# A change to a kernel

A Trainium2 kernel in raw Bass. Each change is traced through the code before it is run; then its result is given, and at the end why.

## The inputs

From the reference program:

~~~python
kernel_name = 'mk_decoder_preln_d1_seqx_r8_259a26'
~~~

The reference program's inputs, by name, type and shape:

~~~text
x: float32 [32, 64, 256]
ctx_2048: float32 [32, 64, 256]
L0_attn_Wq: float32 [256, 256]
L0_attn_Wk: float32 [256, 256]
L0_attn_Wv: float32 [256, 256]
L0_attn_Wo: float32 [256, 256]
L0_xattn_Wq: float32 [256, 256]
L0_xattn_bq: float32 [256]
L0_xattn_Wkv: float32 [256, 512]
L0_xattn_bkv: float32 [512]
L0_xattn_Wp: float32 [256, 256]
L0_xattn_bp: float32 [256]
L0_ffn_gate: float32 [8, 256]
L0_ffn_expert_bias: float32 [8]
L0_ffn_w1: float32 [8, 128, 256]
L0_ffn_w2: float32 [8, 256, 128]
L0_ffn_w3: float32 [8, 128, 256]
L0_ffn_shared_w1: float32 [128, 256]
L0_ffn_shared_w2: float32 [256, 128]
L0_ffn_shared_w3: float32 [128, 256]
~~~

## The kernel

This version passes the check below. Parts that the changes do not touch are left out, as marked.

~~~python
from contextlib import ExitStack
import numpy as np
import concourse.bass as bass
from concourse import mybir
F32 = mybir.dt.float32
BF16 = mybir.dt.bfloat16
F16 = mybir.dt.float16
U16 = mybir.dt.uint16
ALU = mybir.AluOpType
ACT = mybir.ActivationFunctionType
AX = mybir.AxisListType
P = 128
D = 256
C = D // P
H = 16
HD = D // H
G = 4
E = 8
EG = 4
F = 128
NTOK = 32 * 64
T = NTOK // P
SEQ = 64
KEYS = 512
HALF = NTOK // 2
RING = 4
LAG = 4
EPS = 1e-5
LN255 = float(np.log(255.0))
MAGIC = 1.5 * 2.0 ** 23
FLOOR = 1e-8
UNIT = 2.0 ** -24
class Tile:
    def __init__(self, idx):
        self.idx, self.par = idx, idx % 2
    def __add__(self, n):
        return Tile(self.idx + n)
    def starts(self):
        return self.idx == 0
    def exists(self):
        return 0 <= self.idx < T
    def count(self, n, extra=0):
        return self.idx * n + extra
    def due(self, n, extra=0):
        return self.idx * n + extra if self.idx * n + extra > 0 else None
    def pairs(self, n, extra=0):
        return self.idx // 2 * n + extra
def over_tiles(body):
    for t in range(T + 2):
        body(Tile(t))
def layer_kernel(nc, a):
    with ExitStack() as ctx:
        def sb(name, shape, dt=F32):
            return ctx.enter_context(nc.sbuf_tensor(name, shape, dt))
        def sem(name):
            return ctx.enter_context(nc.semaphore(name))
# ... lines 57 to 90 left out
        def beside_zeros(buf, i, h):
            j = h // G % 2
            return buf[:, i, G * (h // (2 * G)) + h % G, j:j + 2, :].rearrange("p a d -> p (a d)")
# ... lines 94 to 114 left out
        mean_var = sb("mean_var", [P, 3, 2])
        var_eps = sb("var_eps", [P, 3])
        rstd = sb("rstd", [P, 3])
        shift = sb("shift", [P, 3])
        normed = sb("normed", [P, 3, D])
        normed_t = sb("normed_t", [P, 3, C, P])
        qk = sb("qk", [P, 2 * H, HD])
        qk_sin = sb("qk_sin", [P, 2 * H, HD])
        qk_rot = sb("qk_rot", [P, 2 * H, HD])
        v_tok = sb("v_tok", [P, H, HD])
        product = sb("product", [P, 2, G, H, HD])
        folded = sb("folded", [P, 2, G, H, HD // 2])
        hs = sb("hs", [P, H, H])
        hs_max = sb("hs_max", [P, H])
        hs_exp = sb("hs_exp", [P, H, H])
        hs_sum = sb("hs_sum", [P, H])
        hs_inv = sb("hs_inv", [P, H])
        ho = sb("ho", [P, H, HD])
        ho_n = sb("ho_n", [P, H, HD])
# ... lines 134 to 157 left out
        ps_score = ctx.enter_context(nc.psum_tensor("ps_score", [P, 2, 2, KEYS], F32))
        ps_pv = ctx.enter_context(nc.psum_tensor("ps_pv", [P, 512], F32))
        bank = {n: ctx.enter_context(nc.psum_tensor(f"ps_{n}", [P, 512], F32)) for n in (5, 6, 7)}
# ... lines 161 to 197 left out
        qkv_kept = sem("qkv_kept")
        rope_done = sem("rope_done")
        multiplied = sem("multiplied")
        fold_done = sem("fold_done")
# ... lines 202 to 239 left out
        settled = sem("settled")
        def heads(ap):
            return ap.rearrange("p (h d) -> p h d", h=H)
        def over(ap, n):
            return ap.unsqueeze(2).to_broadcast([P, ap.shape[1], n])
        block = ctx.enter_context(nc.Block())
        @block.sync
        def _(sp):
            def load_x(t):
                if (due := (t + -1).due(1)) is not None:
                    sp.wait_ge(one_done, due)
                    sp.sem_inc(settled, 1)
                sp.dma_start(x_in[:, t.par, :], a["x"][bass.ds(t.idx, 1)].rearrange("o p d -> (o p) d")
                             ).then_inc(x_loaded[t.par], 16)
            load_x(Tile(0))
            for buf, name in ((ident, "ident"), (w_qkv, "w_qkv"), (rope_cos, "rope_cos"), (rope_sin, "rope_sin")):
                sp.dma_start(buf[:], a[name]).then_inc(qkv_loaded, 16)
            for buf, name in ((w_kv, "w_kv"), (b_k, "b_k"), (b_v, "b_v")):
                sp.dma_start(buf[:], a[name]).then_inc(kv_loaded, 16)
            for q in range(T // 4):
                sp.dma_start(cond_t[:, :, KEYS * q:KEYS * q + KEYS], a["cond_t"][q]).then_inc(cond_loaded[q], 16)
            for buf, name in ((w_o, "w_o"), (w_xq, "w_xq"), (b_xq, "b_xq"), (w_p, "w_p"),
                              (b_p, "b_p"), (w_gate, "w_gate"), (b_expert, "b_expert"),
                              (earlier, "earlier"), (w_s1, "w_s1"), (w_s3, "w_s3"),
                              (w_s2, "w_s2")):
                sp.dma_start(buf[:], a[name]).then_inc(w_loaded, 16)
            load_x(Tile(1))
            for n, name in enumerate(("w_1", "w_3", "w_2")):
                if n > 0:
                    sp.wait_ge(stage_cast, n)
                sp.dma_start(w_stage, a[name]).then_inc(stage_loaded, 16)
            def store(t):
                sp.wait_ge(out_done, t.count(1, 1))
                sp.sem_inc(settled, 1)
                sp.dma_start(a["out"][bass.ds(t.idx, 1)].rearrange("o p d -> (o p) d"), x_out[:]
                             ).then_inc(stored, 16)
            def body(t):
                for h in range(H):
                    if h == 9 and (t + 3).exists():
                        load_x(t + 3)
                    if t.starts() and h == 2:
                        sp.wait_ge(stage_cast, 3)
                    if t.exists():
                        sp.wait_ge(prob_ready, t.count(H, h + 1))
                        sp.sem_inc(settled, 1)
                        if (due := t.due(H, h - RING + 1)) is not None:
                            sp.wait_ge(pv_done, due)
                            sp.sem_inc(settled, 1)
                        sp.dma_start_transpose(prob_t[:, h % RING], prob[:, h % RING, :]
                                               ).then_inc(prob_turned[h % RING], 16)
                    if h == 4 and (t + -2).exists():
                        store(t + -2)
            load_x(Tile(2))
            sp.wait_ge(v_turned, T // 4)
            over_tiles(body)
            sp.wait_ge(stored, 16 * T)
        @block.gpsimd
        def _(pool):
# ... lines 298 to 301 left out
            def ln_scale(kind, t):
                pool.wait_ge(ln_stat[kind], t.count(2, 2))
                pool.sem_inc(settled, 1)
                if (due := t.due(1)) is not None:
                    pool.wait_ge(ln_done[kind], due)
                    pool.sem_inc(settled, 1)
                pool.tensor_scalar(var_eps[:, kind:kind + 1], mean_var[:, kind, 1:2], EPS, None, ALU.add
                    ).then_inc(ln_scaled[kind], 1)
                pool.wait_ge(ln_scaled[kind], t.count(3, 1))
                pool.sem_inc(settled, 1)
                pool.tensor_tensor(rstd[:, kind:kind + 1], var_eps[:, kind:kind + 1], minus_half[:],
                                   ALU.pow).then_inc(ln_scaled[kind], 1)
                pool.wait_ge(ln_scaled[kind], t.count(3, 2))
                pool.sem_inc(settled, 1)
                pool.tensor_scalar(shift[:, kind:kind + 1], mean_var[:, kind, 0:1],
                                   rstd[:, kind:kind + 1], -1.0, ALU.mult, ALU.mult
                    ).then_inc(ln_scaled[kind], 1)
            def add_bias(t):
                pool.wait_ge(ln_done[1], t.count(1, 1))
                pool.sem_inc(settled, 1)
                pool.tensor_tensor(x_one[:, t.par, :], x_one[:, t.par, :], b_p[:], ALU.add).then_inc(bias_added, 1)
            def shift_scores(t):
                pool.wait_ge(hs_shift, t.count(2, 1))
                pool.sem_inc(settled, 1)
                pool.tensor_tensor(hs[:], hs[:], over(hs_max[:], H), ALU.subtract).then_inc(hs_shift, 1)
            def norm_ho(t):
                pool.wait_ge(reduced, t.count(8, 8))
                pool.sem_inc(settled, 1)
                pool.wait_ge(hs_summed, t.count(2, 2))
                pool.sem_inc(settled, 1)
                if (due := t.due(1)) is not None:
                    pool.wait_ge(ho_turned, due)
                    pool.sem_inc(settled, 1)
                pool.tensor_tensor(ho_n[:], ho[:], over(hs_inv[:], HD), ALU.mult).then_inc(ho_done, 1)
            def spread_sums(t):
                pool.wait_ge(sum_inverted, t.count(1, 1))
                pool.sem_inc(settled, 1)
                if (due := t.due(1)) is not None:
                    pool.wait_ge(sum_turned, due)
                    pool.sem_inc(settled, 1)
                for c in range(C):
                    of = sum_inv[:, 2 * G * c:2 * G * c + 2 * G].rearrange("p (j g) -> p g j", j=2)
                    pool.tensor_copy(sum_wide[:, P * c:P * c + P].rearrange("p (g j d) -> p g j d", g=G, j=2),
                                     of.unsqueeze(3).to_broadcast([P, G, 2, HD])).then_inc(sum_spread, 1)
            def choose(t):
                pool.wait_ge(gate_scored, t.count(2, 2))
                pool.sem_inc(settled, 1)
                for i in range(2):
                    if (due := t.due(EG)) is not None:
                        pool.wait_ge(routed_done[i], due)
                        pool.sem_inc(settled, 1)
                sig, biased, rank = gate[:, 1, :], gate[:, 2, :], gate[:, 3, :]
                mine = biased.unsqueeze(2).to_broadcast([P, E, E])
                others = biased.unsqueeze(1).to_broadcast([P, E, E])
                pool.tensor_tensor(biased, sig, b_expert[:], ALU.add).then_inc(gate_chain, 1)
                pool.wait_ge(gate_chain, t.count(11, 1))
                pool.sem_inc(settled, 1)
                pool.tensor_tensor(ahead[:], others, mine, ALU.subtract).then_inc(gate_chain, 1)
                pool.wait_ge(gate_chain, t.count(11, 2))
                pool.sem_inc(settled, 1)
                pool.tensor_scalar(ties[:], ahead[:], 0.0, None, ALU.is_equal).then_inc(gate_chain, 1)
                pool.tensor_scalar(beats[:], ahead[:], 0.0, None, ALU.is_gt).then_inc(gate_chain, 1)
                pool.wait_ge(gate_chain, t.count(11, 4))
                pool.sem_inc(settled, 1)
                pool.tensor_tensor(ties[:], ties[:], earlier[:], ALU.mult).then_inc(gate_chain, 1)
                pool.wait_ge(gate_chain, t.count(11, 5))
                pool.sem_inc(settled, 1)
                pool.tensor_tensor(beats[:], beats[:], ties[:], ALU.add).then_inc(gate_chain, 1)
                pool.wait_ge(gate_chain, t.count(11, 6))
                pool.sem_inc(settled, 1)
                pool.tensor_tensor(ties[:, :, 0:4], beats[:, :, 0:4], beats[:, :, 4:8], ALU.add
                    ).then_inc(gate_chain, 1)
                pool.wait_ge(gate_chain, t.count(11, 7))
                pool.sem_inc(settled, 1)
                pool.tensor_tensor(ties[:, :, 4:6], ties[:, :, 0:2], ties[:, :, 2:4], ALU.add
                    ).then_inc(gate_chain, 1)
                pool.wait_ge(gate_chain, t.count(11, 8))
                pool.sem_inc(settled, 1)
                pool.tensor_tensor(rank, ties[:, :, 4], ties[:, :, 5], ALU.add).then_inc(gate_chain, 1)
                pool.wait_ge(gate_chain, t.count(11, 9))
                pool.sem_inc(settled, 1)
                pool.tensor_scalar(rank, rank, 2.0, None, ALU.is_lt).then_inc(gate_chain, 1)
                pool.wait_ge(gate_chain, t.count(11, 10))
                pool.sem_inc(settled, 1)
                pool.tensor_tensor(routed_gate[:], rank, sig, ALU.mult).then_inc(gate_chain, 1)
            def rope(t):
                pool.wait_ge(qkv_kept, t.count(2, 1))
                pool.sem_inc(settled, 1)
                if (due := t.due(8)) is not None:
                    pool.wait_ge(multiplied, due)
                    pool.sem_inc(settled, 1)
                sw, out = qk[:].rearrange("p h (i j) -> p h i j", j=2), qk_sin[:].rearrange("p h (i j) -> p h i j", j=2)
                sn = rope_sin[:].rearrange("p (i j) -> p i j", j=2).unsqueeze(1).to_broadcast([P, 2 * H, HD // 2, 2])
                for j in range(2):
                    pool.tensor_tensor(out[:, :, :, j], sw[:, :, :, 1 - j], sn[:, :, :, j], ALU.mult
                        ).then_inc(rope_done, 1)
                pool.tensor_tensor(qk_rot[:], qk[:], rope_cos[:].unsqueeze(1).to_broadcast([P, 2 * H, HD]),
                                   ALU.mult).then_inc(rope_done, 1)
                pool.wait_ge(rope_done, t.count(4, 3))
                pool.sem_inc(settled, 1)
                pool.tensor_tensor(qk_rot[:], qk_rot[:], qk_sin[:], ALU.add).then_inc(rope_done, 1)
            def folds(i):
                return 2 * i if i < G else G + i
            def fold(i, t, a_, b_):
                r = i % 2
                if (due := t.due(12, folds(i - 1))) is not None:
                    pool.wait_ge(fold_done, due)
                    pool.sem_inc(settled, 1)
                pool.tensor_tensor(product[:, r], a_, b_, ALU.mult).then_inc(multiplied, 1)
                pool.wait_ge(multiplied, t.count(8, i + 1))
                pool.sem_inc(settled, 1)
                if (due := t.due(8, i - 1)) is not None:
                    pool.wait_ge(reduced, due)
                    pool.sem_inc(settled, 1)
                pool.tensor_tensor(folded[:, r], product[:, r, :, :, 0:HD // 2], product[:, r, :, :, HD // 2:HD],
                                   ALU.add).then_inc(fold_done, 1)
                if i < G:
                    pool.wait_ge(fold_done, t.count(12, 2 * i + 1))
                    pool.sem_inc(settled, 1)
                    pool.tensor_tensor(folded[:, r, :, :, 0:HD // 4], folded[:, r, :, :, 0:HD // 4],
                                       folded[:, r, :, :, HD // 4:HD // 2], ALU.add).then_inc(fold_done, 1)
            def score_products(j, t):
                if j == 0:
                    pool.wait_ge(rope_done, t.count(4, 4))
                    pool.sem_inc(settled, 1)
                q = qk_rot[:, 0:H, :].rearrange("p (g j) d -> p g j d", g=G)[:, :, j, :]
                k = qk_rot[:, H:2 * H, :]
                fold(j, t, q.unsqueeze(2).to_broadcast([P, G, H, HD]),
                     k.unsqueeze(1).to_broadcast([P, G, H, HD]))
            def value_products(j, t):
                if j == 0:
                    pool.wait_ge(hs_exped, t.count(1, 1))
                    pool.sem_inc(settled, 1)
                    pool.wait_ge(qkv_kept, t.count(2, 2))
                    pool.sem_inc(settled, 1)
                pr = hs_exp[:, G * j:G * j + G, :]
                v = v_tok[:].rearrange("p t d -> p d t")
                fold(G + j, t, pr.unsqueeze(2).to_broadcast([P, G, HD, H]),
                     v.unsqueeze(1).to_broadcast([P, G, HD, H]))
            def body(t):
                a, n, m = t + 2, t + 1, t + -1
                for h in range(H):
                    if a.exists() and h == 0 and not t.starts():
                        ln_scale(0, a)
                    if n.exists() and h in (0, 1):
                        value_products(h + 2, n)
                    if n.exists() and h == (6 if t.starts() else 2):
                        norm_ho(n)
                    if m.exists() and h == 2:
                        spread_sums(m)
                    if a.exists() and h == 3:
                        rope(a)
                    if m.exists() and h == 4:
                        ln_scale(2, m)
                    if a.exists() and 5 <= h < 9:
                        score_products(h - 5, a)
                    if m.exists() and h == 7:
                        choose(m)
                    if n.exists():
                        if h == (7 if t.starts() else 6):
                            ln_scale(1, n)
                        if h == 9:
                            add_bias(n)
                    if a.exists() and h == 13:
                        shift_scores(a)
                    if a.exists() and h >= 14:
                        value_products(h - 14, a)
            first, second = Tile(0), Tile(1)
            ln_scale(0, first)
            pool.wait_ge(qkv_loaded, 16 * 4)
            rope(first)
            for j in range(G):
                score_products(j, first)
            shift_scores(first)
            for j in range(G):
                value_products(j, first)
                if j == 1:
                    ln_scale(0, second)
            norm_ho(first)
            pool.wait_ge(k_chain, 6 * (T // 2))
            pool.memset(queries[:].rearrange("p r a j q -> p (r a j q)").bitcast(F32), 0.0).then_inc(rows_cleared, 1)
            rope(second)
            ln_scale(1, first)
            pool.wait_ge(w_loaded, 16 * 11)
            add_bias(first)
            for j in range(G):
                score_products(j, second)
            shift_scores(second)
            ln_scale(0, Tile(2))
            for j in range(2):
                value_products(j, second)
            over_tiles(body)
        @block.scalar
        def _(act):
            act.wait_ge(qkv_loaded, 16 * 4)
            act.copy(ident_bf[:], ident[:]).then_inc(ident_cast, 1)
            act.copy(ident_f16[:], ident[:]).then_inc(ident_cast, 1)
            def keep_keys(t):
                act.wait_ge(k_turned, t + 1)
                act.copy(keys[:, :, P * t:P * t + P], ps_pv[:, :].bitcast(BF16).rearrange("p (a q) -> p a q", a=H // 2)
                         ).then_inc(keys_ready, 1)
# ... lines 503 to 511 left out
            def middle_part_of_keys(u):
                r = u % 2
                act.wait_ge(k_rested, u + 1)
                act.copy(k_parts[:, r, :, :, 1, :].rearrange("p a h d -> p (a h) d"), k_rest[:, r]
                         ).then_inc(k_mid, 1)
            def bias_values(u):
                act.wait_ge(vt_product, u + 1)
                c, q = u // 4, u % 4
                act.activation(v_t[:, c, KEYS * q:KEYS * q + KEYS], ps_score[:, 1, u % 2, :], ACT.Identity,
                               bias=b_v[:, c:c + 1]).then_inc(vt_kept, 1)
# ... lines 522 to 532 left out
            def keep_values(w):
                act.wait_ge(v_turned, w + 1)
                act.copy(values[:, 4 * w:4 * w + 4, :, 0::2, :].rearrange("p a g j d -> p (a g) j d"),
                         ps_score[:, w // 2, w % 2, :].bitcast(F16).rearrange("p (g j d) -> p g j d", j=2, d=HD)
                         ).then_inc(values_ready, 1)
            def ln_apply(kind, x, t):
                act.wait_ge(ln_scaled[kind], t.count(3, 3))
                if (due := t.due(1)) is not None:
                    act.wait_ge(ln_turned[kind], due)
                act.activation(normed[:, kind, :], x, ACT.Identity, bias=shift[:, kind:kind + 1],
                               scale=rstd[:, kind:kind + 1]).then_inc(ln_done[kind], 1)
            def ln_keep(kind, t):
                act.wait_ge(ln_turned[kind], t.count(1, 1))
                if (due := t.due((2, 1, 1)[kind])) is not None:
                    act.wait_ge((qkv_made, xq_made, shared_made)[kind], due)
                act.copy(normed_t[:, kind].rearrange("p c q -> p (c q)"), bank[5][:, 0:D]).then_inc(ln_kept[kind], 1)
            def keep_qkv(i, t):
                act.wait_ge(qkv_made, t.count(2, i + 1))
                if i == 0:
                    if (due := t.due(4)) is not None:
                        act.wait_ge(rope_done, due)
                    act.copy(qk[:].rearrange("p h d -> p (h d)"), bank[6][:, :]).then_inc(qkv_kept, 1)
                else:
                    if (due := t.due(8)) is not None:
                        act.wait_ge(multiplied, due)
                    act.copy(v_tok[:].rearrange("p h d -> p (h d)"), bank[7][:, 0:D]).then_inc(qkv_kept, 1)
            def head_exp(t):
                act.wait_ge(hs_shift, t.count(2, 2))
                if (due := t.due(2)) is not None:
                    act.wait_ge(hs_summed, due)
                if (due := t.due(8)) is not None:
                    act.wait_ge(multiplied, due)
                act.activation(hs_exp[:], hs[:], ACT.Exp, scale=HD ** -0.5).then_inc(hs_exped, 1)
            def keep_ho(t):
                act.wait_ge(ho_turned, t.count(1, 1))
                if (due := t.due(1)) is not None:
                    act.wait_ge(ho_projected, due)
                act.copy(ho_t[:].rearrange("p c q -> p (c q)"), bank[5][:, 0:D]).then_inc(ho_kept, 1)
            def keep_queries(t):
                act.wait_ge(q_turned, t.count(1, 1))
                if (due := (t + -1).due(2 * H)) is not None:
                    act.wait_ge(score_made, due)
                if t.starts():
                    act.wait_ge(rows_cleared, 1)
                for j in range(2):
                    rows = slice(P // 2 * j, P // 2 * j + P // 2)
                    act.copy(queries[rows, t.par, :, j, :], bank_bf[5][rows, :].rearrange("p (a q) -> p a q", q=P)
                             ).then_inc(q_kept, 1)
            def exp_head(h, t):
                s = h % RING
                act.wait_ge(bias_ready, t.count(H, h + 1))
                if (due := t.due(16 * H // RING, 16 * (h // RING))) is not None:
                    act.wait_ge(prob_turned[s], due)
                if h == 2 and t.starts():
                    act.wait_ge(k_split, T // 2)
                if h == 0:
                    if (due := (t + -1).due(1)) is not None:
                        act.wait_ge(sum_inverted, due)
                act.activation(prob[:, s, :].bitcast(U16), score[:, s, :], ACT.Exp,
                               bias=exp_bias[:, s:s + 1], scale=-1.0,
                               accum_out=prob_sum[:, t.par, h:h + 1]).then_inc(prob_ready, 1)
            def keep_xo(t):
                act.wait_ge(pv_done, t.count(H, H))
                if (due := t.due(1)) is not None:
                    act.wait_ge(xo_done, due)
                act.copy(xo_raw[:].rearrange("p c q -> p (c q)"), ps_pv[:, 0:D]).then_inc(xo_kept, 1)
            def gate_exponentials(t):
                act.wait_ge(gate_made, t.count(1, 1))
                if (due := t.due(2)) is not None:
                    act.wait_ge(gate_scored, due)
                act.activation(gate_exp[:], bank[5][:, 0:E], ACT.Exp, scale=-1.0).then_inc(gate_exped, 1)
            def shared_tanhs(t):
                act.wait_ge(shared_made, t.count(1, 1))
                if (due := t.due(2)) is not None:
                    act.wait_ge(shared_chain, due)
                act.activation(shared_tanh[:], bank[7][:, 0:P], ACT.Tanh, scale=0.5).then_inc(shared_tanhed, 1)
            def route(i, t):
                act.wait_ge(gate_chain, t.count(11, 11))
                act.wait_ge(ln_done[2], t.count(1, 1))
                if (due := t.due(2)) is not None:
                    act.wait_ge(routed_turned, due)
                for e in range(EG * i, EG * i + EG):
                    act.activation(routed[:, e, :], normed[:, 2, :], ACT.Copy, scale=routed_gate[:, e:e + 1]
                                   ).then_inc(routed_done[i], 1)
            def keep_routed(i, t):
                act.wait_ge(routed_turned, t.count(2, i + 1))
                if (due := t.due(4)) is not None:
                    act.wait_ge(hidden_made, due)
                act.copy(routed_t[:, EG * i:EG * i + EG].rearrange("p e c q -> p (e c q)"), bank_bf[6 + i]
                         ).then_inc(routed_kept, 1)
            def hidden_tanh(i, t):
                act.wait_ge(hidden_made, t.count(4, 2 * i + 1))
                if (due := t.due(4, 2 * i)) is not None:
                    act.wait_ge(hidden_chain, due)
                act.activation(tanh[:].rearrange("p e q -> p (e q)"), bank[(5, 7)[i]][:, :], ACT.Tanh, scale=0.5
                               ).then_inc(hidden_tanhed, 1)
            def body(t):
                a, n, m, o = t + 2, t + 1, t + -1, t + -2
                late = 2 if t.starts() else 0
                behind = late // 2
                for h in range(H):
                    if o.exists() and h == 1:
                        hidden_tanh(1, o)
                    if m.exists() and h == 15:
                        hidden_tanh(0, m)
                    if t.starts() and h == 2:
                        head_exp(n)
                    if a.exists():
                        if h == 1 + behind:
                            ln_apply(0, x_in[:, a.par, :], a)
                        if h == 2 + behind:
                            ln_keep(0, a)
                        if h == 4 + behind:
                            keep_qkv(0, a)
                        if h == 7:
                            keep_qkv(1, a)
                    if m.exists() and h == 2:
                        keep_xo(m)
                    if n.exists() and h == 7 + late:
                        keep_ho(n)
                    if m.exists():
                        if h == 8:
                            ln_apply(2, x_two[:], m)
                        if h == 9:
                            ln_keep(2, m)
                        if h == 10:
                            gate_exponentials(m)
                    if n.exists():
                        if h == 10 + late:
                            ln_apply(1, x_one[:, n.par, :], n)
                        if h == 11 + late:
                            ln_keep(1, n)
                    if m.exists() and h == 12:
                        shared_tanhs(m)
                    if m.exists() and h == 11:
                        route(0, m)
                    if m.exists() and t.exists() and h == 12:
                        route(1, m)
                    if n.exists() and h == 13 + late:
                        keep_queries(n)
                    if m.exists() and h in (13, 14):
                        keep_routed(h - 13, m)
                    if a.exists() and h == 13:
                        head_exp(a)
                    if t.exists():
                        exp_head(h, t)
            first, second = Tile(0), Tile(1)
            ln_apply(0, x_in[:, 0, :], first)
            ln_keep(0, first)
            keep_qkv(0, first)
            keep_qkv(1, first)
            act.wait_ge(kv_loaded, 16 * 3)
            for u in range(T // 2 + 2):
# ... lines 686 to 705 left out
        def _(dve):
            def quantise_keys(u):
# ... lines 708 to 718 left out
                dve.wait_ge(k_chain, step.count(6, 3))
                dve.tensor_tensor(k_int[:], kp, over(k_inv[:], HD), ALU.mult).then_inc(k_chain, 1)
                dve.wait_ge(k_chain, step.count(6, 4))
                dve.tensor_scalar(k_int[:], k_int[:], MAGIC, MAGIC, ALU.add, ALU.subtract
# ... lines 723 to 737 left out
            def low_part_of_keys(u):
                r = u % 2
                dve.wait_ge(k_mid, u + 1)
                dve.tensor_tensor(k_parts[:, r, :, :, 2, :].rearrange("p a h d -> p (a h) d"), k_rest[:, r],
                                  k_parts[:, r, :, :, 1, :].rearrange("p a h d -> p (a h) d"),
                                  ALU.subtract).then_inc(k_split, 1)
# ... lines 744 to 750 left out
            def value_maxima(c):
                dve.wait_ge(vt_kept, T // 4 * (c + 1))
                dve.tensor_reduce(v_max[:, c:c + 1], v_t[:, c, :], AX.X, ALU.max, apply_absolute_value=True
                                  ).then_inc(v_chain, 1)
            def scale_values():
                dve.wait_ge(w_loaded, 16 * 11)
                dve.wait_ge(v_chain, 2)
                dve.tensor_scalar(v_scale[:], v_max[:], 1.0 / 127.0, FLOOR, ALU.mult, ALU.max).then_inc(v_chain, 1)
                dve.wait_ge(v_chain, 3)
                dve.reciprocal(v_inv[:], v_scale[:]).then_inc(v_chain, 1)
# ... lines 761 to 771 left out
            def cast_experts(i):
                dve.wait_ge(stage_loaded, 16 * (i + 1))
                w = (w_1, w_3, w_2)[i]
                dve.tensor_copy(w[:].rearrange("p e c f -> p e (c f)") if i < 2 else w[:], w_stage
                                ).then_inc(stage_cast, 1)
            def ln_gather(kind, x, t):
                if (due := t.due(3)) is not None:
                    dve.wait_ge(ln_scaled[kind], due)
                dve.bn_stats(stats[:, kind, :], x).then_inc(ln_stat[kind], 1)
            def ln_combine(kind, t):
                dve.wait_ge(ln_stat[kind], t.count(2, 1))
                dve.sem_inc(settled, 1)
                dve.bn_aggr(mean_var[:, kind, :], stats[:, kind, :]).then_inc(ln_stat[kind], 1)
            def reduce_scores(j, t):
                dve.wait_ge(fold_done, t.count(12, 2 * j + 2))
                if j == 0:
                    if (due := t.due(1)) is not None:
                        dve.wait_ge(hs_exped, due)
                dve.tensor_reduce(hs[:, G * j:G * j + G, :], folded[:, j % 2, :, :, 0:HD // 4], AX.X, ALU.add).then_inc(reduced, 1)
            def largest_score(t):
                dve.wait_ge(reduced, t.count(8, 4))
                dve.tensor_reduce(hs_max[:], hs[:], AX.X, ALU.max).then_inc(hs_shift, 1)
            def sum_scores(t):
                dve.wait_ge(hs_exped, t.count(1, 1))
                dve.tensor_reduce(hs_sum[:], hs_exp[:], AX.X, ALU.add).then_inc(hs_summed, 1)
            def invert_sums(t):
                dve.wait_ge(hs_summed, t.count(2, 1))
                if (due := t.due(1)) is not None:
                    dve.wait_ge(ho_done, due)
                dve.reciprocal(hs_inv[:], hs_sum[:]).then_inc(hs_summed, 1)
            def reduce_values(j, t):
                dve.wait_ge(fold_done, t.count(12, 2 * G + j + 1))
                if j == 0:
                    if (due := t.due(1)) is not None:
                        dve.wait_ge(ho_done, due)
                dve.tensor_reduce(ho[:, G * j:G * j + G, :], folded[:, j % 2], AX.X, ALU.add).then_inc(reduced, 1)
            def add_one(t):
                dve.wait_ge(ho_projected, t.count(1, 1))
                dve.wait_ge(x_loaded[t.par], t.pairs(16, 16))
                if (due := (t + -1).due(1)) is not None:
                    dve.wait_ge(two_done, due)
                dve.tensor_tensor(x_one[:, t.par, :], x_in[:, t.par, :], bank[7][:, 0:D], ALU.add).then_inc(one_done, 1)
            def largest_query(t):
                dve.wait_ge(xq_made, t.count(1, 1))
                dve.tensor_reduce(q_max[:], heads(bank[6][:, 0:D]), AX.X, ALU.max, apply_absolute_value=True
                                  ).then_inc(q_chain, 1)
            def quantise_queries(t):
                dve.wait_ge(q_chain, t.count(6, 1))
                dve.tensor_scalar(q_scale[:], q_max[:], HD ** -0.5 / 127.0, FLOOR, ALU.mult, ALU.max).then_inc(q_chain, 1)
                dve.wait_ge(q_chain, t.count(6, 2))
                dve.reciprocal(q_inv[:], q_scale[:]).then_inc(q_chain, 1)
                if (due := (t + -1).due(2 * H)) is not None:
                    dve.wait_ge(score_kept, due)
                dve.tensor_scalar(q_neg[:, t.par, :], q_scale[:], -1.0, None, ALU.mult).then_inc(q_chain, 1)
                dve.wait_ge(q_chain, t.count(6, 4))
                dve.scalar_tensor_tensor(out=q_float[:], in0=heads(bank[6][:, 0:D]), scalar=HD ** -0.5,
                                         in1=over(q_inv[:], HD), op0=ALU.mult, op1=ALU.mult).then_inc(q_chain, 1)
                dve.wait_ge(q_chain, t.count(6, 5))
                if (due := t.due(1)) is not None:
                    dve.wait_ge(q_turned, due)
                dve.tensor_scalar(q_parts[:, :, 0:3, :], q_float[:].unsqueeze(2).to_broadcast([P, H, 3, HD]),
                                  MAGIC, MAGIC, ALU.add, ALU.subtract).then_inc(q_chain, 1)
            def keep_scores(h, t):
                s = h % RING
# ... lines 836 to 855 left out
            def cross_sum(t):
                dve.wait_ge(prob_ready, t.count(H, H))
                if (due := t.due(2)) is not None:
                    dve.wait_ge(sum_spread, due)
                dve.reciprocal(sum_inv[:], prob_sum[:, t.par, :]).then_inc(sum_inverted, 1)
            def cross_norm(t):
# ... lines 862 to 865 left out
                dve.tensor_tensor(xo_t[:].rearrange("p c q -> p (c q)"), bank[5][:, 0:D],
                                  xo_raw[:].rearrange("p c q -> p (c q)"), ALU.mult).then_inc(xo_done, 1)
            def add_two(t):
                dve.wait_ge(xo_projected, t.count(1, 1))
# ... lines 870 to 872 left out
                if (due := t.due(1)) is not None:
                    dve.wait_ge(ln_done[2], due)
                dve.tensor_tensor(x_two[:], x_one[:, t.par, :], bank[6][:, 0:D], ALU.add).then_inc(two_done, 1)
            def gate_scores(t):
                dve.wait_ge(gate_exped, t.count(1, 1))
# ... lines 878 to 883 left out
            def route_last(t):
# ... lines 885 to 888 left out
                for e in range(EG, E):
                    dve.tensor_scalar(routed[:, e, :], normed[:, 2, :], routed_gate[:, e:e + 1], None, ALU.mult
                                      ).then_inc(routed_done[1], 1)
            def silu_mul(t, chain, n, at, out, th, first_, second):
                dve.scalar_tensor_tensor(out=th, in0=th, scalar=1.0, in1=first_, op0=ALU.add, op1=ALU.mult
                                         ).then_inc(chain, 1)
                dve.wait_ge(chain, t.count(n, at + 1))
                dve.scalar_tensor_tensor(out=out, in0=th, scalar=0.5, in1=second, op0=ALU.mult, op1=ALU.mult
                                         ).then_inc(chain, 1)
            def shared_hidden(t):
                dve.wait_ge(shared_tanhed, t.count(1, 1))
                if (due := t.due(1)) is not None:
                    dve.wait_ge(moe_made, due)
                silu_mul(t, shared_chain, 2, 0, shared_h[:], shared_tanh[:], bank[7][:, 0:P],
                         bank[7][:, P:2 * P])
# ... lines 904 to 913 left out
            def add_out(t):
                dve.wait_ge(moe_made, t.count(1, 1))
                if (due := t.due(16)) is not None:
                    dve.wait_ge(stored, due)
                dve.tensor_tensor(x_out[:], x_two[:], bank[6][:, 0:D], ALU.add).then_inc(out_done, 1)
            def loaded(t):
                dve.wait_ge(x_loaded[t.par], t.pairs(16, 16))
            def body(t):
                a, n, m, o = t + 2, t + 1, t + -1, t + -2
                late = 2 if t.starts() else 0
                for h in range(H):
                    if t.exists():
                        keep_scores(h, t)
                    if a.exists():
                        if h == 0:
                            loaded(a)
                            ln_gather(0, x_in[:, a.par, :], a)
                        if h in (9, 10, 12, 13):
                            reduce_scores((9, 10, 12, 13).index(h), a)
                    if m.exists():
                        if h == (3 if t.exists() else 1):
                            cross_sum(m)
                        if h == 6:
                            add_two(m)
                    if n.exists():
                        if h == 0 and not t.starts():
                            sum_scores(n)
                        if h in (1, 2) and not t.starts():
                            reduce_values(h, n)
                        if h == 8 + late:
                            add_one(n)
                    if t.exists():
                        bias(h, t)
                    if t.starts():
                        if h == 0:
                            reduce_scores(1, n)
                            cast_experts(2)
                        if h == 1:
# ... lines 952 to 967 left out
                        if h == 5:
                            cross_norm(m)
                        if h == 6:
                            dve.wait_ge(two_done, m.count(1, 1))
                            ln_gather(2, x_two[:], m)
                            ln_combine(2, m)
                    if n.exists() and not t.starts():
                        if h == 0:
                            invert_sums(n)
                        if h in (0, 3):
                            reduce_values(h, n)
                    if n.exists() and h == 8 + late:
                        dve.wait_ge(one_done, n.count(1, 1))
                        ln_gather(1, x_one[:, n.par, :], n)
                    if n.exists() and h == 8 + late:
                        ln_combine(1, n)
                    if m.exists():
                        if h == 10:
                            gate_scores(m)
                        if h == 13:
                            shared_hidden(m)
                            if not t.exists():
                                route_last(m)
                    if n.exists() and h == 12 + late:
                        largest_query(n)
                        quantise_queries(n)
                    if a.exists():
                        if h == 13:
                            largest_score(a)
            first, second = Tile(0), Tile(1)
            loaded(first)
            ln_gather(0, x_in[:, 0, :], first)
            ln_combine(0, first)
            dve.memset(routed_both[:].bitcast(F32), 0.0).then_inc(rows_set, 1)
            dve.memset(q_parts[:], 0.0).then_inc(rows_set, 1)
            dve.wait_ge(rows_set, 2)
            for u in range(T // 2 + 2):
# ... lines 1005 to 1040 left out
            def product_chunks(out, lhs, rhs, start=True, stop=True):
                for c in range(C):
                    mm = pe.matmul(out, lhs[c], rhs[c], start=start and c == 0, stop=stop and c == C - 1)
                return mm
            def turn_two(out, src):
                for c in range(C):
                    mm = pe.transpose(out[:, P * c:P * c + P], src[:, P * c:P * c + P], ident[:])
                return mm
# ... lines 1049 to 1096 left out
            def ln_turn(kind, t):
                pe.wait_ge(ln_done[kind], t.count(1, 1))
                if kind == 1:
                    if (due := (t + -1).due(1)) is not None:
                        pe.wait_ge(gate_exped, due)
                turn_two(bank[5], normed[:, kind, :]).then_inc(ln_turned[kind], 1)
# ... lines 1103 to 1112 left out
            def own_values(c, t):
                mm = pe.matmul(bank[7][:, 0:D], normed_t[:, 0, c, :], w_qkv[:, c, 2 * D:3 * D], start=c == 0,
                               stop=c == C - 1)
                if c == C - 1:
                    mm.then_inc(qkv_made, 1)
            def ho_turn(t):
                pe.wait_ge(ho_done, t.count(1, 1))
                turn_two(bank[5], ho_n[:].rearrange("p h d -> p (h d)")).then_inc(ho_turned, 1)
# ... lines 1121 to 1164 left out
            def sum_turn(t):
                pe.wait_ge(sum_spread, t.count(2, 2))
                for c in range(C):
                    mm = pe.transpose(bank[5][:, P * c:P * c + P], sum_wide[:, P * c:P * c + P], ident[:])
                mm.then_inc(sum_turned, 1)
# ... lines 1170 to 1312 left out
def kernel(x, ctx_2048, L0_attn_Wq, L0_attn_Wk, L0_attn_Wv, L0_attn_Wo, L0_xattn_Wq, L0_xattn_bq,
# ... lines 1314 to 1317 left out
    def chunked(w):
        return np.asarray(w).reshape(C, P, -1).transpose(1, 0, 2)
    def experts_in(w):
        return np.asarray(w).reshape(E, F, C, P).transpose(3, 0, 2, 1).reshape(P, E, C * F)
# ... lines 1322 to 1356 left out
    aps = {n: nc.dram_tensor(f"in_{n}", v.shape, F32, kind="ExternalInput").ap() for n, v in arrays.items()}
    aps["out"] = nc.dram_tensor("out_0", (T, P, D), F32, kind="ExternalOutput").ap()
# ... lines 1359 to 1362 left out
~~~

## The check

Each version is built for the chip and then run in the instruction-level simulator with its race detector on. The run must end, and the outputs must be finite and agree with the reference within bounds. A version can fail by a data race, a semaphore race, a deadlock, NaN or inf, wrong values, a read of memory that it has not written, or a refusal by the build. The simulator fills memory that was never written with NaN and refuses most reads of bytes that still belong to an earlier tile.

## Change 1, to the kernel above

~~~diff
--- before.py
+++ after.py
@@ -26,6 +26,7 @@
 RING = 4
 LAG = 4
 EPS = 1e-5
+FOLDED = (1, 2, 5, 6, 9, 10, 11, 12)
 LN255 = float(np.log(255.0))
 MAGIC = 1.5 * 2.0 ** 23
 FLOOR = 1e-8
@@ -121,7 +122,7 @@
         qk = sb("qk", [P, 2 * H, HD])
         qk_sin = sb("qk_sin", [P, 2 * H, HD])
         qk_rot = sb("qk_rot", [P, 2 * H, HD])
-        v_tok = sb("v_tok", [P, H, HD])
+        v_tok = sb("v_tok", [P, HD, H])
         product = sb("product", [P, 2, G, H, HD])
         folded = sb("folded", [P, 2, G, H, HD // 2])
         hs = sb("hs", [P, H, H])
@@ -400,14 +401,13 @@
                 pool.wait_ge(rope_done, t.count(4, 3))
                 pool.sem_inc(settled, 1)
                 pool.tensor_tensor(qk_rot[:], qk_rot[:], qk_sin[:], ALU.add).then_inc(rope_done, 1)
-            def folds(i):
-                return 2 * i if i < G else G + i
-            def fold(i, t, a_, b_):
-                r = i % 2
-                if (due := t.due(12, folds(i - 1))) is not None:
+            def multiply(i, t, a_, b_):
+                if (due := t.due(12, FOLDED[i - 2] - (12 if i < 2 else 0))) is not None:
                     pool.wait_ge(fold_done, due)
                     pool.sem_inc(settled, 1)
-                pool.tensor_tensor(product[:, r], a_, b_, ALU.mult).then_inc(multiplied, 1)
+                pool.tensor_tensor(product[:, i % 2], a_, b_, ALU.mult).then_inc(multiplied, 1)
+            def fold(i, t):
+                r = i % 2
                 pool.wait_ge(multiplied, t.count(8, i + 1))
                 pool.sem_inc(settled, 1)
                 if (due := t.due(8, i - 1)) is not None:
@@ -415,19 +415,20 @@
                     pool.sem_inc(settled, 1)
                 pool.tensor_tensor(folded[:, r], product[:, r, :, :, 0:HD // 2], product[:, r, :, :, HD // 2:HD],
                                    ALU.add).then_inc(fold_done, 1)
-                if i < G:
-                    pool.wait_ge(fold_done, t.count(12, 2 * i + 1))
-                    pool.sem_inc(settled, 1)
-                    pool.tensor_tensor(folded[:, r, :, :, 0:HD // 4], folded[:, r, :, :, 0:HD // 4],
-                                       folded[:, r, :, :, HD // 4:HD // 2], ALU.add).then_inc(fold_done, 1)
+            def fold_more(i, t):
+                r = i % 2
+                pool.wait_ge(fold_done, t.count(12, FOLDED[i]))
+                pool.sem_inc(settled, 1)
+                pool.tensor_tensor(folded[:, r, :, :, 0:HD // 4], folded[:, r, :, :, 0:HD // 4],
+                                   folded[:, r, :, :, HD // 4:HD // 2], ALU.add).then_inc(fold_done, 1)
             def score_products(j, t):
                 if j == 0:
                     pool.wait_ge(rope_done, t.count(4, 4))
                     pool.sem_inc(settled, 1)
                 q = qk_rot[:, 0:H, :].rearrange("p (g j) d -> p g j d", g=G)[:, :, j, :]
                 k = qk_rot[:, H:2 * H, :]
-                fold(j, t, q.unsqueeze(2).to_broadcast([P, G, H, HD]),
-                     k.unsqueeze(1).to_broadcast([P, G, H, HD]))
+                multiply(j, t, q.unsqueeze(2).to_broadcast([P, G, H, HD]),
+                         k.unsqueeze(1).to_broadcast([P, G, H, HD]))
             def value_products(j, t):
                 if j == 0:
                     pool.wait_ge(hs_exped, t.count(1, 1))
@@ -435,48 +436,78 @@
                     pool.wait_ge(qkv_kept, t.count(2, 2))
                     pool.sem_inc(settled, 1)
                 pr = hs_exp[:, G * j:G * j + G, :]
-                v = v_tok[:].rearrange("p t d -> p d t")
-                fold(G + j, t, pr.unsqueeze(2).to_broadcast([P, G, HD, H]),
-                     v.unsqueeze(1).to_broadcast([P, G, HD, H]))
+                multiply(G + j, t, pr.unsqueeze(2).to_broadcast([P, G, HD, H]),
+                         v_tok[:].unsqueeze(1).to_broadcast([P, G, HD, H]))
             def body(t):
                 a, n, m = t + 2, t + 1, t + -1
-                for h in range(H):
-                    if a.exists() and h == 0 and not t.starts():
-                        ln_scale(0, a)
-                    if n.exists() and h in (0, 1):
-                        value_products(h + 2, n)
-                    if n.exists() and h == (6 if t.starts() else 2):
+                if a.exists() and not t.starts():
+                    ln_scale(0, a)
+                if n.exists():
+                    value_products(2, n)
+                    value_products(3, n)
+                    fold(G + 2, n)
+                    fold(G + 3, n)
+                    if not t.starts():
                         norm_ho(n)
-                    if m.exists() and h == 2:
-                        spread_sums(m)
-                    if a.exists() and h == 3:
-                        rope(a)
-                    if m.exists() and h == 4:
-                        ln_scale(2, m)
-                    if a.exists() and 5 <= h < 9:
-                        score_products(h - 5, a)
-                    if m.exists() and h == 7:
-                        choose(m)
-                    if n.exists():
-                        if h == (7 if t.starts() else 6):
-                            ln_scale(1, n)
-                        if h == 9:
-                            add_bias(n)
-                    if a.exists() and h == 13:
-                        shift_scores(a)
-                    if a.exists() and h >= 14:
-                        value_products(h - 14, a)
+                if m.exists():
+                    spread_sums(m)
+                if a.exists():
+                    rope(a)
+                    score_products(0, a)
+                    score_products(1, a)
+                if n.exists() and t.starts():
+                    norm_ho(n)
+                    ln_scale(1, n)
+                if m.exists():
+                    ln_scale(2, m)
+                if a.exists():
+                    fold(0, a)
+                    fold(1, a)
+                    fold_more(0, a)
+                if n.exists() and not t.starts():
+                    ln_scale(1, n)
+                if a.exists():
+                    fold_more(1, a)
+                    score_products(2, a)
+                    score_products(3, a)
+                if m.exists():
+                    choose(m)
+                if a.exists():
+                    fold(2, a)
+                    fold(3, a)
+                    fold_more(2, a)
+                    fold_more(3, a)
+                if n.exists():
+                    add_bias(n)
+                if a.exists():
+                    shift_scores(a)
+                    value_products(0, a)
+                    value_products(1, a)
+                    fold(G, a)
+                    fold(G + 1, a)
+            def all_scores(t):
+                for j in range(0, G, 2):
+                    score_products(j, t)
+                    score_products(j + 1, t)
+                    for i in (j, j + 1):
+                        fold(i, t)
+                    for i in (j, j + 1):
+                        fold_more(i, t)
             first, second = Tile(0), Tile(1)
             ln_scale(0, first)
             pool.wait_ge(qkv_loaded, 16 * 4)
             rope(first)
-            for j in range(G):
-                score_products(j, first)
+            all_scores(first)
             shift_scores(first)
-            for j in range(G):
-                value_products(j, first)
-                if j == 1:
-                    ln_scale(0, second)
+            value_products(0, first)
+            value_products(1, first)
+            fold(G, first)
+            fold(G + 1, first)
+            ln_scale(0, second)
+            value_products(2, first)
+            value_products(3, first)
+            fold(G + 2, first)
+            fold(G + 3, first)
             norm_ho(first)
             pool.wait_ge(k_chain, 6 * (T // 2))
             pool.memset(queries[:].rearrange("p r a j q -> p (r a j q)").bitcast(F32), 0.0).then_inc(rows_cleared, 1)
@@ -484,12 +515,13 @@
             ln_scale(1, first)
             pool.wait_ge(w_loaded, 16 * 11)
             add_bias(first)
-            for j in range(G):
-                score_products(j, second)
+            all_scores(second)
             shift_scores(second)
             ln_scale(0, Tile(2))
-            for j in range(2):
-                value_products(j, second)
+            value_products(0, second)
+            value_products(1, second)
+            fold(G, second)
+            fold(G + 1, second)
             over_tiles(body)
         @block.scalar
         def _(act):
@@ -555,7 +587,7 @@
                 else:
                     if (due := t.due(8)) is not None:
                         act.wait_ge(multiplied, due)
-                    act.copy(v_tok[:].rearrange("p h d -> p (h d)"), bank[7][:, 0:D]).then_inc(qkv_kept, 1)
+                    act.copy(v_tok[:].rearrange("p d h -> p h d"), heads(bank[7][:, 0:D])).then_inc(qkv_kept, 1)
             def head_exp(t):
                 act.wait_ge(hs_shift, t.count(2, 2))
                 if (due := t.due(2)) is not None:
@@ -670,10 +702,10 @@
                         route(1, m)
                     if n.exists() and h == 13 + late:
                         keep_queries(n)
+                    if a.exists() and h == 14:
+                        head_exp(a)
                     if m.exists() and h in (13, 14):
                         keep_routed(h - 13, m)
-                    if a.exists() and h == 13:
-                        head_exp(a)
                     if t.exists():
                         exp_head(h, t)
             first, second = Tile(0), Tile(1)
@@ -783,7 +815,7 @@
                 dve.sem_inc(settled, 1)
                 dve.bn_aggr(mean_var[:, kind, :], stats[:, kind, :]).then_inc(ln_stat[kind], 1)
             def reduce_scores(j, t):
-                dve.wait_ge(fold_done, t.count(12, 2 * j + 2))
+                dve.wait_ge(fold_done, t.count(12, FOLDED[j] + 2))
                 if j == 0:
                     if (due := t.due(1)) is not None:
                         dve.wait_ge(hs_exped, due)
@@ -928,8 +960,11 @@
                         if h == 0:
                             loaded(a)
                             ln_gather(0, x_in[:, a.par, :], a)
-                        if h in (9, 10, 12, 13):
-                            reduce_scores((9, 10, 12, 13).index(h), a)
+                        if h in (10, 11):
+                            reduce_scores(h - 10, a)
+                        if h == 14:
+                            reduce_scores(2, a)
+                            reduce_scores(3, a)
                     if m.exists():
                         if h == (3 if t.exists() else 1):
                             cross_sum(m)
@@ -939,7 +974,9 @@
                         if h == 0 and not t.starts():
                             sum_scores(n)
                         if h in (1, 2) and not t.starts():
-                            reduce_values(h, n)
+                            reduce_values(h - 1, n)
+                        if h == 4 and not t.starts():
+                            reduce_values(3, n)
                         if h == 8 + late:
                             add_one(n)
                     if t.exists():
@@ -974,8 +1011,8 @@
                     if n.exists() and not t.starts():
                         if h == 0:
                             invert_sums(n)
-                        if h in (0, 3):
-                            reduce_values(h, n)
+                        if h == 3:
+                            reduce_values(2, n)
                     if n.exists() and h == 8 + late:
                         dve.wait_ge(one_done, n.count(1, 1))
                         ln_gather(1, x_one[:, n.par, :], n)
@@ -992,7 +1029,7 @@
                         largest_query(n)
                         quantise_queries(n)
                     if a.exists():
-                        if h == 13:
+                        if h == 14:
                             largest_score(a)
             first, second = Tile(0), Tile(1)
             loaded(first)
~~~

### Trace

1. Hunks, in order.
 - `FOLDED = (1, 2, 5, 6, 9, 10, 11, 12)`: new constant, the place of each fold in the 12 `fold_done` increments of a tile.
 - `v_tok` goes from `[P, H, HD]` to `[P, HD, H]`, same bytes.
 - `fold` is split into `multiply` (`product`, `multiplied`), `fold` (`folded`, `fold_done`) and `fold_more` (`folded`, `fold_done`).
 - `score_products` and `value_products` now call `multiply` only.
 - The Pool `body` is rewritten as a straight list; `all_scores` is new; both Pool prologue parts are regrouped.
 - ACT: the `v_tok` copy is permuted; `head_exp(a)` moves from h 13 to h 14, before that step's `keep_routed`.
 - DVE: `reduce_scores` waits `FOLDED[j] + 2`; scores move to h 10, 11 and 14; values move to h 1, 2, 3, 4; `largest_score` moves to h 14.

2. `FOLDED` against issue order. Pool issues fold 0, fold 1, more 0, more 1, fold 2, fold 3, more 2, more 3, then folds 4, 5, 6, 7. The counts are 1, 2, 3, 4, 5, 6, 7, 8, 9, 10, 11, 12. Folds 0..7 sit at 1, 2, 5, 6, 9, 10, 11, 12, which matches the tuple. `fold_more(j)` sits at 3, 4, 7, 8, which is `FOLDED[j] + 2`. `reduce_values` waits `2 * G + j + 1`, which is 9..12. The counts agree.

3. Can a wait on an intermediate count be met by the later of two instructions in flight, for example `multiplied` 1 with mult 0 and mult 1 both issued? All these increments come from Pool. The Trainium skill's GPSIMD page says each core starts N+1 after its share of N, and an instruction completes when all eight cores are done. So N+1 cannot complete before N, and the count identifies its instruction.

4. `product` reuse. `multiply(i)` waits `t.due(12, FOLDED[i - 2] - (12 if i < 2 else 0))`. For i = 0 on Tile 2 this is 24 + 11 - 12 = 23, fold 6 of Tile 1, the last reader of slot 0. For i = 1 it is 24, fold 7. For i = 2 it is 25, fold 0 of Tile 2. For i = 6 it is 24 + 9 = 33, fold 4. On Tile 0, i = 0 and 1 give -1 and 0, so no wait and no earlier reader. Each reader is covered.

5. `folded` reuse. `fold(i)` waits `t.due(8, i - 1)` on `reduced`. For Tile 2, i = 0 gives 15, which is `reduce_values(2)` of Tile 1, reader of slot 0. For i = 4 it gives 19, which is `reduce_scores(2)`. The new value order on DVE is h 1 for j 0, h 2 for j 1, h 3 for j 2, h 4 for j 3, so the counts mean what the waits assume. Closed by `reduced` being raised once per reduction in that order.

6. `v_tok`. ACT writes `v_tok[:].rearrange("p d h -> p h d")` from `heads(bank[7][:, 0:D])`; both are [P, 16, 16] F32, a PSUM read and an SBUF write, both legal for ScalarE. The product reads `v_tok[:]` as [P, d, h], the same values as the old permuted view. The waits `qkv_kept` 2 and `multiplied` 8t order the two. No fault here.

7. ACT `head_exp(a)` at h 14. It waits `hs_shift`, raised by DVE `largest_score(a)` at h 14 and then Pool `shift_scores(a)`. ACT has issued `exp_head` 0..13 by then. The part of `bias` at h 14 that might wait on ACT is left out and is not guessed at. No printed line closes a cycle here.

8. Pool body in a middle trip, t = 5: n = 6, a = 7. `ln_scale(1, n)` stands after `fold_more(0, a)`. It waits `ln_stat[1]`, raised by DVE at h = 8 because `late` is 0. DVE meets `reduce_scores(0, a)` only at h = 10. DVE reaches h 8 without needing the folds of a, so this trip is free of that cycle.

9. Pool body in the first trip, t = 0: n = Tile 1, a = Tile 2, m does not exist. Pool issues `value_products(2, n)`, `value_products(3, n)`, `fold(G + 2, n)`, `fold(G + 3, n)`, `rope(a)`, `score_products(0, a)`, `score_products(1, a)`. Then comes the branch:
 `if n.exists() and t.starts():`
 `norm_ho(n)`
 `ln_scale(1, n)`
 Only after that come `fold(0, a)`, `fold(1, a)`, `fold_more(0, a)`. At the branch `fold_done` has at most 24: 12 each from Tiles 0 and 1.

10. Which DVE line feeds that `ln_scale(1, n)`? Pool executes `pool.wait_ge(ln_stat[kind], t.count(2, 2))` with Tile 1: `ln_stat[1]` >= 4. Tile 0 contributes 2. The other two are `ln_gather(1, x_one[:, n.par, :], n)` and `ln_combine(1, n)`, under `h == 8 + late`. At t = 0, `late = 2`, so this is h = 10. `add_one(n)`, which makes `x_one` for it, is at h = 10 too.

11. What does DVE do earlier within h = 10? The loop runs `keep_scores(10, t)`, then the `a.exists()` block with `if h in (10, 11): reduce_scores(h - 10, a)`, and only then the `n.exists()` block with `add_one(n)`, then `bias`, then `ln_gather(1, ...)`. `reduce_scores(0, Tile 2)` waits `t.count(12, FOLDED[j] + 2)` = 24 + 3 = 27 on `fold_done`.

12. Is there another source for either count? `fold_done` 25, 26 and 27 come only from `fold(0, a)`, `fold(1, a)` and `fold_more(0, a)` on Pool, all queued behind `ln_scale(1, n)`. The DVE queue is in order, so `add_one(n)` and the two `ln_stat[1]` increments sit behind the wait for 27. Could the left-out DVE lines in the `t.starts()` section raise `ln_stat[1]` for Tile 1 earlier? Its input `x_one` for Tile 1 is written by `add_one` at h = 10, and the printed gather and combine already are Tile 1's pair. So Pool waits for DVE, and DVE waits for Pool.

13. Was the same pair ordered before the change? Before, at t = 0, Pool ran score 0 with both folds, then `norm_ho`, score 1, score 2, and `ln_scale(1, n)` at h 7. DVE needed scores 0 and 1 at h 9 and 10, both ahead of that `ln_scale`. The new list puts every fold of a behind it, and that ordering is gone.

14. Remaining places. In the prologue, `all_scores(second)` has fold 3 waiting `reduced` 10, which is `reduce_scores(1, n)` at DVE h = 0 of t = 0, without a need for anything later on Pool. The last trips, where a does not exist, skip the folds. PE's place for `ho_turn` is left out.

15. Weighing. Data layout, counts and buffer reuse hold. The cycle at t = 0 depends on no timing: Pool stops at `ln_stat[1]` >= 4 and DVE at `fold_done` >= 27. The forecast is that the run stops for ever during the first trip of the body, before any output is stored.

Verdict before the run: it deadlocks (chance of passing: 3 in 100).

### Result

The version deadlocked.

~~~text
DeadlockException: Deadlock detected!
simulate(): machine quiescent with 17 timeline(s) still parked — deadlock:
  Core 0: DVE waits for PL, PL waits for DVE.
  Core 0: DVE is stuck at I-6610 (EventSemaphore, just before kernel.py:822): fold_done (Sem156) is 24 and must be >= 27. PL I-1724 (TensorTensor, kernel.py:416) would add 1, but comes 9 instructions after I-1710, where PL is stuck; 167 more instructions would add to it.
  Core 0: PL is stuck at I-1710 (EventSemaphore, just before kernel.py:309): ln_stat1 (Sem138) is 2 and must be >= 4. DVE I-6620 (BNStats, kernel.py:812) would add 1, but comes 7 instructions after I-6610, where DVE is stuck; 29 more instructions would add to it.
  Core 0: PE is stuck at I-10670 (Matmult, kernel.py:1184): score_kept (Sem127) is 22 and must be >= 23. DVE I-6626 (TensorScalarPtr, kernel.py:878) would add 1, but comes 11 instructions after I-
~~~

## Trying a fix

Steps 9 to 12 hold: Pool at `ln_stat1` 2, needing 4, and DVE at `fold_done` 24, needing 27, are that cycle; the cut PE entry follows DVE. Pool must issue `fold_more(0, a)` before `ln_scale(1, n)`; moving the latter keeps DVE's schedule.

~~~diff
--- before.py
+++ after.py
@@ -458,5 +458,4 @@
                 if n.exists() and t.starts():
                     norm_ho(n)
-                    ln_scale(1, n)
                 if m.exists():
                     ln_scale(2, m)
@@ -465,5 +464,5 @@
                     fold(1, a)
                     fold_more(0, a)
-                if n.exists() and not t.starts():
+                if n.exists():
                     ln_scale(1, n)
                 if a.exists():
~~~

Pool now brings `fold_done` to 27 before `ln_scale(1, n)`, so DVE can issue `add_one(n)` and raise `ln_stat[1]` to 4. `norm_ho(n)` stays early enough for `ho_projected`, and `fold(0, a)` and `fold(1, a)` need only `reduced` 15 and 16. No counts change. The remaining risk is a second cycle around `head_exp(a)` at h 14, or a race in the left-out lines, which the first stop may have hidden. Chance of passing: 80 in 100.

The patched version passed the check.

The pass confirms that the cycle is gone and that neither race detector nor values object; the patched version was not run on a chip. The patch cures the fault, gives up only the early place of `ln_scale(1, n)` in the first trip, and keeps the regrouping. "Pool must issue" is too strong: DVE could instead take `reduce_scores(0, a)` after `ln_combine(1, n)` in that trip, which was not tried.

## Why change 1 failed

The rule comes from the code: two in-order queues may not each hold the increment that the other needs behind their own wait. The passing kernel was protected because score products 0 and 1, with both folds, stood before `ln_scale(1, n)` in the first trip. A chip would hang too (not run): the Trainium skill's hang page lists unsatisfiable semaphore waits as a cause of hangs.

The trace in hindsight. Steps 9 to 12 hold and decided the case, and step 13 names the lost protection correctly. Steps 7 and 14 leaned on left-out lines (`bias`, the place of `ho_turn`); the patched version keeps those lines and passed, so their doubts of a further deadlock are settled for the simulator. Step 14's remark that the last trips skip the folds is true only of those of `a`: at t = 14, Tile 15 is `n`, and `fold(G + 2, n)` and `fold(G + 3, n)` still run.

To carry over. When a queue's instruction list is regrouped, take each wait in every kind of trip (the first, where offsets such as `late` differ, a middle one and the last ones), and check that the other engine reaches the matching increment without needing something now queued behind that wait.
